# A change to a kernel

A Trainium2 kernel in raw Bass. Each change is traced through the code before it is run; then its result is given, and at the end why.

## The inputs

From the reference program:

~~~python
kernel_name = 'mk_sandwich_d1_jaxref_r8_d1d55c'
~~~

The reference program's inputs, by name, type and shape:

~~~text
L0_attn_x: float32 [4, 1024, 128]
L0_attn_W_dq: float32 [128, 32]
L0_attn_W_uq: float32 [32, 128]
L0_attn_W_dkv: float32 [128, 32]
L0_attn_W_uk: float32 [32, 128]
L0_attn_W_uv: float32 [32, 128]
L0_attn_W_o: float32 [128, 128]
L0_ffn_wqkv: float32 [2, 128, 1536]
L0_ffn_q_scale: float32 [2, 64]
L0_ffn_k_scale: float32 [2, 64]
L0_ffn_wo: float32 [2, 512, 128]
L0_ffn_ln_g: float32 [2, 128]
L0_ffn_ln_b: float32 [2, 128]
L0_ffn_w1: float32 [2, 128, 682]
L0_ffn_b1: float32 [2, 682]
L0_ffn_w2: float32 [2, 341, 128]
L0_ffn_b2: float32 [2, 128]
~~~

## The kernel

This version passes the check below. Parts that the changes do not touch are left out, as marked.

~~~python
import math
from contextlib import ExitStack
import numpy as np
import concourse.bass as bass
from concourse import mybir
F32 = mybir.dt.float32
BF16 = mybir.dt.bfloat16
ALU = mybir.AluOpType
ACT = mybir.ActivationFunctionType
AX = mybir.AxisListType
B, S, D = 4, 1024, 128
P = 128
NT = B * S // P
TB = S // P
NCH = NT // 4
# ... lines 16 to 29 left out
DEPTH, HEADS, DH, WIN = 2, 8, 64, 64
# ... lines 31 to 33 left out
HID = int(D * 4 * 2 / 3)
HC = 114
HCS = [HC, HC, HID - 2 * HC]
def ge(eng, sem, count):
    if isinstance(count, int) and count <= 0:
        return
    eng.wait_ge(sem, count)
def carry_wait(dve, sb):
    dve.memset(sb["spare"], 0.0)
def load_half(sp, io, sb, b, g, half):
    into = sb["stack_in"][half][g]
    q_src = io["q_parts"][b, half, g].rearrange("a d j n -> (a d) (j n)").unsqueeze(1).broadcast_to((3 * DK, 3, HG * 512))
    k_src = io["k_parts"][b, half, g].rearrange("d r j n -> (d r) (j n)").unsqueeze(0).broadcast_to((3, 3 * DK, HG * 512))
    sp.dma_start(sb["qs"][0:ROWS, g, half, :, :], q_src).then_inc(into, 16)
    sp.dma_start(sb["ks"][0:ROWS, g, half, :, :], k_src).then_inc(into, 16)
def load_group(sp, io, sb, b, g):
    for half in range(2):
        load_half(sp, io, sb, b, g, half)
def send_parts(sp, io, sb, c):
    pair, half, place, parts_out = c // 2, c % 2, c % PARTS, sb["parts_out"]
# ... lines 54 to 65 left out
    def tile(name, shape, dt=F32):
        nonlocal at
        t = nc.alloc_sbuf_tensor_at(name, shape, dt, offset=at)
        at += -(-math.prod(shape[1:]) * (2 if dt is BF16 else 4) // 32) * 32
        return t
    return tile
def project(nc, io, sb):
    with ExitStack() as ctx:
        tile = shelf(nc, sb["arena"] + PROB_AT)
        def sem(name):
            return ctx.enter_context(nc.semaphore(name))
# ... lines 77 to 88 left out
        psT = ctx.enter_context(nc.psum_tensor("p_psT", [P, 2, 512], F32))
# ... lines 90 to 92 left out
        x_in = [sem("x_first"), sem("x_second"), sem("x_third"), sem("x_fourth"), sem("x_rest")]
        w_in, shift_done = sem("w_in"), sem("shift_done")
        stats_done, mean_done, var_done, rstd_done = sem("stats_done"), sem("mean_done"), sem("var_done"), sem("rstd_done")
        xn_done, xnT_done, xnT_copied = sem("xn_done"), sem("xnT_done"), sem("xnT_copied")
        down_turned, down_copied, w_done = sem("down_turned"), sem("down_copied"), sem("w_done")
        qk_done, v_done, v_copied = sem("qk_done"), sem("v_done"), sem("v_copied")
        hi_done, rem1_done, mid_done, parts_done = sem("hi_done"), sem("rem1_done"), sem("mid_done"), sem("parts_done")
        parts_out = sb["parts_out"]
        ones_set, w_copied = sem("ones_set"), sem("w_copied")
# ... lines 102 to 161 left out
        def _(pool):
            pool.memset(sb["mhalf"], -0.5).then_inc(ones_set, 1)
            pool.memset(sb["eps"], EPS).then_inc(ones_set, 1)
            pool.memset(sb["v_flat"], 1.0).then_inc(ones_set, 1)
            def powers(c, par):
                pool.wait_ge(mean_done, c + 1)
                at_least(pool, xn_done, 0, c, -1)
                pool.tensor_tensor(ve[:, par, :], mv[:, par, :, 1], sb["eps"][:, 0:4], ALU.add).then_inc(var_done, 1)
                pool.wait_ge(var_done, c + 1)
                pool.tensor_tensor(rstd[:, par, :], ve[:, par, :], sb["mhalf"][:, 0:4], ALU.pow).then_inc(rstd_done, 1)
# ... lines 172 to 178 left out
        def _(dve):
            def mean(c, par):
                if c < 5:
                    dve.wait_ge(x_in[c], 16)
                for t in range(4):
                    i = dve.bn_stats(stats[:, par, t, :], sb["x"][:, c * 4 + t, :])
                i.then_inc(stats_done, 1)
                dve.wait_ge(stats_done, c + 1)
                at_least(dve, shift_done, 0, c, -1)
                at_least(dve, rstd_done, 0, c, -1)
                carry_wait(dve, sb)
                for t in range(4):
                    i = dve.bn_aggr(mv[:, par, t, :], stats[:, par, t, :])
                i.then_inc(mean_done, 1)
            def shifts(c, par):
                dve.wait_ge(rstd_done, c + 1)
                at_least(dve, xn_done, 0, c, -1)
                dve.scalar_tensor_tensor(out=shift[:, par, :], in0=mv[:, par, :, 0], scalar=-1.0, in1=rstd[:, par, :],
                                         op0=ALU.mult, op1=ALU.mult).then_inc(shift_done, 1)
            def remainder(c, par):
                for w in range(2):
                    dve.wait_ge(hi_done, 2 * c + w + 1)
                    dve.tensor_tensor(rem[:, par, w, :], psQK[:, w, :], parts[c % PARTS][:, w, 0, :], ALU.subtract).then_inc(rem1_done, 1)
            def low(c, par, w):
                place = c % PARTS
                dve.wait_ge(mid_done, 2 * c + w + 1)
                dve.tensor_tensor(parts[place][:, w, 2, :], rem[:, par, w, :], parts[place][:, w, 1, :], ALU.subtract).then_inc(parts_done, 1)
# ... lines 206 to 337 left out
def at_least(eng, sem, base, t, k):
    if isinstance(t, int) and t + k <= 0:
        return
    eng.wait_ge(sem, base + t + k)
W_PIECES = 4
W_LOADS = 16 * (1 + 2 * DEPTH + W_PIECES)
LATE_LOADS = 16 * (1 + DEPTH)
# ... lines 345 to 347 left out
def load_scales(sp, io, sb):
    for l in range(DEPTH):
        for w, name in ((0, "q_scale"), (1, "k_scale")):
            sp.dma_start(sb["scales"][:, l, w, :], io[name][l:l + 1, :].broadcast_to((P, DH))).then_inc(sb["w_in"], 16)
def load_qkv_piece(sp, io, sb, piece):
    n = DEPTH * 3 * INNER // W_PIECES
    l, first = piece * n // (3 * INNER), piece * n % (3 * INNER)
    sp.dma_start(sb["wqkv"][:, piece * n:(piece + 1) * n], io["wqkv"][l][:, first:first + n]).then_inc(sb["w_in"], 16)
def load_late_weights(sp, io, sb):
    loads = [(sb["mask_w"], io["c_mask_w"])]
    for l in range(DEPTH):
# ... lines 359 to 361 left out
def load_mlp_weights(nc, sp, io, sb, layer):
    w_in, w2, b1 = sb["f_in"], sb["w2"], sb["b1"]
    sp.dma_start(sb["w1"], io["w1"][layer]).then_inc(w_in, 16)
    w2_l = io["w2"][layer]
    sp.dma_start(w2[:, 0:2, :], w2_l[0:2 * HC, :].rearrange("(c p) n -> p c n", p=HC)).then_inc(w_in, 16)
    sp.dma_start(w2[0:HCS[2], 2, :], w2_l[2 * HC:HID, :]).then_inc(w_in, 16)
# ... lines 368 to 377 left out
def attend_and_layers(nc, io, sb):
    with ExitStack() as ctx:
        def early(name, shape, dt=F32):
            return ctx.enter_context(nc.sbuf_tensor(name, shape, dt))
        def sem(name):
            return ctx.enter_context(nc.semaphore(name))
# ... lines 384 to 397 left out
        wqkv = tile("w_wqkv", [P, DEPTH * 3 * INNER])
        v = [tile(f"w_v{r}_", [P, INNER]) for r in range(2)]
        scales = tile("w_scales", [P, DEPTH, 2, DH])
# ... lines 401 to 403 left out
        tile = shelf(nc, arena + QS_AT)
        cos, sin = tile("w_cos", [P, TB, 2, DH]), tile("w_sin", [P, TB, 2, DH])
        raw = tile("w_raw", [P, 2, 2 * INNER])
        wo, mask_w = tile("w_wo", [P, DEPTH * 4 * D]), tile("w_mask", [P, TB, P], BF16)
        v += [tile("w_v2_", [P, INNER])]
        w_prob = tile("w_prob", [P, 2, 2, 4, P])
        tile = shelf(nc, arena + KS_AT)
        t1, rot = tile("w_t1", [P, 2, 2 * INNER]), tile("w_rot", [P, 2, 2 * INNER])
        vb = [tile(f"w_vb{r}_", [P, INNER]) for r in range(4)]
        qT, w_oT = tile("w_qT", [P, 2, 4, P]), tile("w_oT", [P, 4, P])
        v += [tile("w_v3_", [P, INNER])]
        tile = shelf(nc, arena + V_AT)
        sq, t2 = tile("w_sq", [P, 2 * INNER]), tile("w_t2", [P, 2 * INNER])
        hT = [tile("w_hT0", [P, P + 1])] + hT
        tile = shelf(nc, arena + V_AT + 9216)
        w1, w2 = tile("f_w1", [P, 2 * HID]), tile("f_w2", [HC, 3, D])
        b1, b2 = tile("f_b1", [HC, 2, 3]), tile("f_b2", [P, D])
        lg, lb = tile("f_lg", [P, 1]), tile("f_lb", [P, 1])
        shift, carry_m = tile("f_shift", [P, P]), tile("f_carry", [P, P])
        f_stats, f_mv = tile("f_stats", [P, 2, 4, 2, 6]), tile("f_mv", [P, 2, 4, 2])
# ... lines 424 to 429 stand in the diff
        last = tile("f_last", [P, NCH + 1, WIN])
        ss, ssm, rn = early("w_ss", [P, 2, 16, 2]), early("w_ssm", [P, 2, 24]), early("w_rn", [P, 2, 24])
        bias = early("w_bias", [P, 2, HEADS])
        den, rden = early("w_den", [P, 2, HEADS]), early("w_rden", [P, 2, HEADS])
        spent = sb["o_tok"].rearrange("p t n -> p (t n)")
        act_t = spent[0:HC, 0:6 * 512].rearrange("p (r m n) -> p r m n", r=2, m=3)
        hn = spent[:, 6 * 512:8 * 512].rearrange("p (r t n) -> p r t n", r=2, t=4)
        yn = raw[:, :, :].rearrange("p r (t n) -> p r t n", n=D)[:, :, 0:4, :]
        sb["wqkv"], sb["scales"], sb["wo"], sb["mask_w"] = wqkv[:, :], scales[:, :, :, :], wo[:, :], mask_w[:, :, :]
        sb["w1"], sb["w2"], sb["b1"], sb["b2"] = w1[:, :], w2[:, :, :], b1[:, :, :], b2[:, :]
        sb["lg"], sb["lb"], sb["shift"], sb["carry_m"] = lg[:, :], lb[:, :], shift[:, :], carry_m[:, :]
        with ExitStack() as banks:
            psM = banks.enter_context(nc.psum_tensor("a_psM", [P, MRING, 512], F32))
            psE = banks.enter_context(nc.psum_tensor("a_psE", [P, NRING, 512], F32))
        psEb = psE[:, :, :].bitcast(BF16)
        psQK = ctx.enter_context(nc.psum_tensor("w_psQK", [P, 2, 512], F32))
        psT0 = ctx.enter_context(nc.psum_tensor("w_psT0_", [P, 512], F32))
        psV = ctx.enter_context(nc.psum_tensor("w_psV", [P, 512], F32))
        psS = ctx.enter_context(nc.psum_tensor("w_psS", [P, 2, 512], F32))
        psT1 = ctx.enter_context(nc.psum_tensor("w_psT1_", [P, 512], F32))
        psO = ctx.enter_context(nc.psum_tensor("psO", [P, 512], F32))
# ... lines 451 to 453 left out
        psY = [psT[1], psO[:, :]]
        stack_in, nm_in = sb["stack_in"], [sem("nm_in_a"), sem("nm_in_b")]
        m_ready, m_read = sem("m_ready"), sem("m_read")
        e_ready, e_read = sem("e_ready"), sem("e_read")
        masked, av_done, o_copied, rec_done = sem("masked"), sem("av_done"), sem("o_copied"), sem("rec_done")
        nm_merged, nm_step, nm_parts = sem("nm_merged"), sem("nm_step"), sem("nm_parts")
        m_o_done, m_o_copied = sem("m_o_done"), sem("m_o_copied")
        m_stats_done, m_mean_done = [sem("m_stats_a"), sem("m_stats_x")], [sem("m_mean_a"), sem("m_mean_x")]
        m_var_done, m_rstd_done = [sem("m_var_a"), sem("m_var_x")], [sem("m_rstd_a"), sem("m_rstd_x")]
        m_shift_done = [sem("m_shift_a"), sem("m_shift_x")]
        an_done, x1_done, xf_done = sem("m_an_done"), sem("m_x1_done"), sem("m_xf_done")
        w_in, late_in, tab_in, tables, zeroed = sb["w_in"], sb["late_in"], sem("w_tab_in"), sem("w_tables"), sem("w_zeroed")
        vb_in = [sem(f"w_vb_in{r}") for r in range(4)]
        xT_done, hT_copied, carried = sem("w_xT_done"), sem("w_hT_copied"), sem("w_carried")
        qk_done, v_done, sq_done, ss_done, ssm_done, rn_done = (sem("w_" + x) for x in ("qk_done", "v_done", "sq_done", "ss_done", "ssm_done", "rn_done"))
        v_copied, raw_done, t1_done, t2_done, rot_done, unit_done = (sem("w_" + x) for x in ("v_copied", "raw_done", "t1_done", "t2_done", "rot_done", "unit_done"))
        qkT_done, qT_copied, kT_copied = sem("w_qkT_done"), sem("w_qT_copied"), sem("w_kT_copied")
        s_done, bias_done, exp_done = sem("w_s_done"), sem("w_bias_done"), sem("w_exp_done")
        rden_done, prob_done = sem("w_rden_done"), sem("w_prob_done")
        pT_done, pT_copied = [sem("w_pT_done0"), sem("w_pT_done1")], [sem("w_pT_copied0"), sem("w_pT_copied1")]
        lav_done, oT_copied, y_done, xw_done = sem("w_av_done"), sem("w_oT_copied"), sem("w_y_done"), sem("w_xf_done")
        f_in, last_set = sb["f_in"], sem("f_last_set")
        shifted, f_stats_done, f_mean_done, f_var_done, f_rstd_done = (sem("f_" + x) for x in ("shifted", "stats_done", "mean_done", "var_done", "rstd_done"))
        hn_done, hnT_done, f_hT_done, u_done, gate_done, act_done = (sem("f_" + x) for x in ("hn_done", "hnT_done", "hT_done", "u_done", "gate_done", "act_done"))
# ... lines 478 to 483 stand in the diff
        GROUPS = range(NSTAGE * NGR)
        MIX_NORMS = (3, 7)
        def send_maxima(queue, s, half):
            queue.wait_ge(e_read, E_SLOT["n", s, half] + 1)
            cols = slice(512 * half, 512 * half + 512)
            queue.dma_start(qs[ROWS:KROWS, s % NG, half, :, :], nmT[:, s % 2, cols].unsqueeze(1).broadcast_to((NM, HG, 512))).then_inc(nm_in[half], 16)
        @block.sync
        def _(sp):
            def spread_v(T):
                r = T % 4
                sp.wait_ge(v_copied, T + 1)
                ge(sp, lav_done, 2 * T - 4)
                sp.dma_start(vb[r][WIN:P, :], v[r][0:WIN, :]).then_inc(vb_in[r], 16)
                sp.dma_start(vb[(r + 1) % 4][0:WIN, :], v[r][WIN:P, :]).then_inc(vb_in[r], 16)
            def load_tables():
                sp.dma_start(cos[:, :, :, :], io["c_cos"]).then_inc(tab_in, 16)
                sp.dma_start(sin[:, :, :, :], io["c_sin"]).then_inc(tab_in, 16)
            for c in (2, 3):
                send_parts(sp, io, sb, c)
            for half in range(2):
# ... lines 504 to 521 left out
                    load_output_weights(sp, io, sb)
                if 1 <= e < 3:
                    for c in (2 * e + 2, 2 * e + 3):
                        send_parts(sp, io, sb, c)
                if e == 3:
                    for place in range(PARTS):
                        sp.wait_ge(sb["parts_out"][place], 16 * 6 * (1 + (place < NCH - PARTS)))
                    load_scales(sp, io, sb)
                if 4 <= e < 4 + W_PIECES:
                    load_qkv_piece(sp, io, sb, e - 4)
            sp.wait_ge(av_done, (NSTAGE - 1) * NGR)
            load_late_weights(sp, io, sb)
            for half in range(2):
                sp.wait_ge(nm_in[half], 16 * NSTAGE)
            sp.wait_ge(zeroed, 4)
            for T in range(DEPTH * NT):
                if T > 0 and T % NT == 0:
                    sp.wait_ge(t1_done, T)
                    sp.wait_ge(t2_done, T)
                    load_tables()
                if T % NT == 8:
# ... lines 543 to 552 stand in the diff
                s, (i, j, kc) = u // NMU, MAX_UNITS[u % NMU]
                g, r = s % NG, max_slot(u)
                if u % NMU in (0, NM_A):
                    pe.wait_ge(stack_in[u % NMU // NM_A][g], 32 * (s // NG + 1))
                n = min(512, (i + 1) * P - 512 * kc)
                share = max_share(u)
                at = u % share * n
                if u % share == 0:
                    ge(pe, m_read, r - MRING + 1)
                if LEAD <= u < LEAD + 3 * FAST and u % 2 == 0:
                    pe.matmul(psM[:, m_bank(r), at:at + P], sb["ident"], sb["x"][:, 0, :], start=True, stop=True)
                mm = pe.matmul(psM[:, m_bank(r), at:at + n], qs[0:ROWS, g, i // 4, j, i % 4 * P:(i % 4 + 1) * P], ks[0:ROWS, g, kc, j, 0:n],
                               start=True, stop=True)
                if u % share == share - 1:
                    mm.then_inc(m_ready, 1)
            def score(G, j):
                e, (qc, kt) = G // NGR, EXP_GROUPS[G % NGR]
                g, r = e % NG, E_SLOT["s", G, j]
                q0 = max(512 * qc, kt * P)
                w = 512 * (qc + 1) - q0
                if kt == 0 and j == 0:
# ... lines 574 to 644 left out
            def turn_x(T):
                layer, t = T // NT, T % NT
                ge(pe, xm_done, NCH * (layer - 1) + t // 4 + 1)
# ... lines 648 to 658 left out
                pe.transpose(out, sb["xf"][:, T % NT, :], sb["ident"]).then_inc(xT_done, 1)
# ... lines 660 to 675 left out
            def turn_qk(T):
# ... lines 677 to 680 left out
                if layer > 0 and t == 0:
                    pe.wait_ge(xm_done, NCH * layer - 1)
# ... lines 683 to 718 left out
            def block_values(T, b):
                r = T % 4
                pe.wait_ge(pT_copied[b], T + 1)
                if b == 0:
                    if T == 0:
                        pe.wait_ge(m_o_copied, 3)
                    if T % NT == 0:
                        ge(pe, xm_done, T // NT * NCH)
# ... lines 727 to 779 left out
            def shift_half(C):
# ... lines 781 to 788 left out
                pe.matmul(h, shift[:, :], sb["xf"][:, 4 * c:4 * c + 4, WIN:D], start=True, stop=False, skip_group_check=True)
                pe.matmul(h[:, 0, :], carry_m[:, :], last[:, c, :], start=False, stop=False, skip_group_check=True)
                pe.matmul(h[:, 1:4, :], carry_m[:, :], sb["xf"][:, 4 * c:4 * c + 3, WIN:D], start=False, stop=True, skip_group_check=True).then_inc(shifted, 1)
# ... lines 792 to 799 left out
            def up(C):
                layer, c = C // NCH, C % NCH
                pe.wait_ge(f_hT_done, C + 1)
                n = 0
                for m in range(3):
                    for w in (1, 0):
                        if c == 0 and n < 2:
                            pe.wait_ge(exp_done, 2 * (layer + 1) * NT - 1 + n)
                        if c == 0 and n == 2:
                            pe.wait_ge(pT_copied[0], (layer + 1) * NT)
                        ge(pe, gate_done if (n - 3) % 2 == 0 else act_done, 3 * C + (n - 3) // 2 + 1)
                        M = HCS[m]
                        pe.matmul(psU[n % 3][0:M, :], w1[:, w * HID + m * HC:w * HID + m * HC + M], f_hT[:, C % 2, :],
                                  start=True, stop=True).then_inc(u_done, 1)
                        n += 1
            def down(C):
                layer, c = C // NCH, C % NCH
                p = C % 2
                pe.wait_ge(act_done, 3 * C + 3)
                ge(pe, xm_done, C - 1)
                if c == 0:
                    pe.wait_ge(pT_copied[1], (layer + 1) * NT)
# ... lines 822 to 831 stand in the diff
                    pe.wait_ge(m_read, M_TAIL)
                    turn_x(0)
                if G == LAST_G - 11:
                    pe.wait_ge(w_in, W_LOADS)
                    turn_x(1)
                    project_qk(0, (0,))
                if G == LAST_G - 10:
                    project_qk(0, (1,))
                if G == LAST_G - 9:
                    project_v(0)
                if G == LAST_G - 6:
                    pe.wait_ge(m_read, M_TAIL + 1)
                    turn_x(2)
                    project_qk(1, (0,))
                if G == LAST_G - 5:
                    project_qk(1, (1,))
                if G == LAST_G - 4:
                    project_v(1)
                if G == LAST_G - 2:
                    pe.wait_ge(m_read, M_TAIL + 2)
# ... lines 852 to 889 left out
            for layer in range(DEPTH):
# ... lines 891 to 918 left out
                if layer + 1 < DEPTH:
# ... lines 920 to 933 left out
        def _(act):
# ... lines 935 to 986 left out
            def layers_input(b, h):
                act.wait_ge(m_shift_done[1], b + 1)
                for t in range(4):
                    n = TB * b + 4 * h + t
                    i = act.activation(sb["xf"][:, n, :], sb["x"][:, n, :], ACT.Identity, scale=rstd_of(1, b, h, t), bias=m_shift[:, 1, h, t:t + 1])
# ... lines 992 to 1080 left out
            def gelu(C, m):
                M = HCS[m]
                act.wait_ge(u_done, 6 * C + 2 * m + 1)
                ge(act, act_done, 3 * C + m - 2)
                act.activation(gate[0:M, m, :], psU[2 * m % 3][0:M, :], ACT.Gelu, bias=b1[0:M, 1, m:m + 1]).then_inc(gate_done, 1)
            def normal_y(c):
# ... lines 1087 to 1089 left out
                for t in range(4):
                    i = act.activation(yn[:, p, t, :], sb["xf"][:, 4 * c + t, :], ACT.Identity, scale=l_rstd[:, p, t:t + 1], bias=l_shift[:, p, t:t + 1])
# ... lines 1092 to 1110 left out
            copy_outputs(NSTAGE - 1, 1)
            squares(2)
            for layer in range(DEPTH):
                C0, T0 = layer * NCH, (layer + 1) * NT
                final = layer + 1 == DEPTH
                for s in range(1 if layer == 0 else 0, NT + 1):
                    window_slot(layer, s)
                act.wait_ge(f_in, (layer + 1) * MLP_LOADS)
                affine(C0)
                copy_pT(T0 - 1)
                affine(C0 + 1)
                for m in range(3):
                    gelu(C0, m)
                copy_oT(T0 - 1)
                for c in range(2, NCH):
                    affine(C0 + c)
                    for m in range(3):
                        gelu(C0 + c - 1, m)
                    if final and c >= 4:
                        normal_y(c - 4)
# ... lines 1131 to 1137 stand in the diff
                    copy_hT(T0 + 1)
                    copy_raw(T0)
                    gelu(C0 + NCH - 1, 0)
                    squares(T0)
                    gelu(C0 + NCH - 1, 1)
                    gelu(C0 + NCH - 1, 2)
        @block.gpsimd
        def _(pool):
            def mask(G):
                p = prob[G % NPROB][:, :, 0:P]
                pool.wait_ge(e_read, E_SLOT["s", G, HG - 1] + 1)
                pool.affine_select(p, p, [[0, HG], [1, P]], ALU.is_ge, 0.0, base=0, channel_multiplier=-1).then_inc(masked, 1)
            def cut_maxima(s, half):
                step = (2 * s + half) * 3
                tiles = slice(4 * half, 4 * half + 4)
                whole = nm[:, s % 2, 0, tiles, :].rearrange("p i j -> p (i j)")
                part = [nmp[:, s % 2, tiles, :, a].rearrange("p i j -> p (i j)") for a in range(3)]
                if half == 0:
                    pool.wait_ge(m_read, max_slot(s * NMU + NM_A - 1) + 1)
                else:
# ... lines 1158 to 1162 left out
                pool.tensor_tensor(nmr[:, half, :], whole, part[0], ALU.subtract).then_inc(nm_step, 1)
# ... lines 1164 to 1166 left out
                pool.tensor_tensor(part[2], nmr[:, half, :], part[1], ALU.subtract).then_inc(nm_parts, 1)
            def add_a(b, h):
                pool.wait_ge(an_done, 2 * b + h + 1)
                x = sb["x"][:, TB * b + 4 * h:TB * b + 4 * h + 4, :]
                pool.tensor_tensor(x, x, attn[:, h, :, :], ALU.add).then_inc(x1_done, 1)
            def powers_m(w, b):
# ... lines 1173 to 1175 left out
                pool.tensor_tensor(ve, var, sb["eps"][:, 0:8], ALU.add).then_inc(m_var_done[w], 1)
                pool.wait_ge(m_var_done[w], b + 1)
                pool.tensor_tensor(m_rstd[:, w, :, :].rearrange("p h t -> p (h t)"), ve, sb["mhalf"][:, 0:8], ALU.pow).then_inc(m_rstd_done[w], 1)
            def rotate(T):
# ... lines 1180 to 1182 left out
                for half in range(2):
                    for w in range(2):
                        tab = sin[:, T % TB, w, half * 32:half * 32 + 32].unsqueeze(1).broadcast_to((P, HEADS, 32))
                        i = pool.tensor_tensor(out[:, w, :, half, :], src[:, w, :, 1 - half, :], tab, ALU.mult)
# ... lines 1187 to 1190 left out
                pool.tensor_tensor(rot[:, T % 2, :], t1[:, T % 2, :], t2[:, :], ALU.add).then_inc(rot_done, 1)
            def norms(T):
# ... lines 1193 to 1199 left out
                pool.tensor_tensor(rn[:, T % 2, 0:n], ssm[:, T % 2, 0:n], sb["mhalf"][:, 0:n], ALU.pow).then_inc(rn_done, 1)
            def tables_of(layer):
                pool.wait_ge(tab_in, 32 * (layer + 1))
                for w in range(2):
                    sc = sb["scales"][:, layer:layer + 1, w, :].broadcast_to((P, TB, DH))
                    pool.tensor_tensor(cos[:, :, w, :], cos[:, :, w, :], sc, ALU.mult).then_inc(tables, 1)
                    for half in range(2):
                        sc = sb["scales"][:, layer:layer + 1, w, 32 - 32 * half:64 - 32 * half].broadcast_to((P, TB, 32))
                        part = slice(32 * half, 32 * half + 32)
                        pool.tensor_tensor(sin[:, :, w, part], sin[:, :, w, part], sc, ALU.mult).then_inc(tables, 1)
            def powers(C):
                p = C % 2
                pool.wait_ge(f_mean_done, C + 1)
                ge(pool, hn_done, C - 1)
                pool.tensor_tensor(f_ve[:, p, :], f_mv[:, p, :, 1], sb["eps"][:, 0:4], ALU.add).then_inc(f_var_done, 1)
                pool.wait_ge(f_var_done, C + 1)
                pool.tensor_tensor(f_rstd[:, p, :], f_ve[:, p, :], sb["mhalf"][:, 0:4], ALU.pow).then_inc(f_rstd_done, 1)
            def add_b2(C):
                c = C % NCH
                pool.wait_ge(hn_done, C + 1)
                xs = sb["xf"][:, 4 * c:4 * c + 4, :]
                pool.tensor_tensor(xs, xs, b2[:, :].unsqueeze(1).broadcast_to((P, 4, D)), ALU.add).then_inc(b2_added, 1)
            def powers_y(c):
                p = c % 2
                pool.wait_ge(l_mean_done, c + 1)
                ge(pool, yn_done, c - 1)
# ... lines 1226 to 1231 stand in the diff
                pool.tensor_tensor(xs, yn[:, c % 2, :, :], xs, ALU.add).then_inc(out_done, 1)
            cut_maxima(0, 0)
            cut_maxima(0, 1)
            for G in GROUPS:
                e, n = G // NGR, G % NGR
                qc, kt = EXP_GROUPS[n]
                if kt >= 4 * qc:
                    mask(G)
                if n == 2 and e + 1 < NSTAGE:
                    cut_maxima(e + 1, 0)
                if n == 9 and e + 1 < NSTAGE:
                    cut_maxima(e + 1, 1)
                for b in range(B - 1):
                    for h in range(2):
                        if project_group(b, 1) + 5 + 2 * h == G:
                            add_a(b, h)
                    for w in range(2):
                        if project_group(b, 1) + 2 + 12 * w == G:
                            powers_m(w, b)
                if G == LAST_G - 8:
# ... lines 1252 to 1254 left out
                if G == LAST_G:
                    norms(1)
            for layer in range(DEPTH):
                C0 = layer * NCH
                final = layer + 1 == DEPTH
                if layer > 0:
                    pool.wait_ge(tables, layer * 6 + 6)
                for T in range(layer * NT if layer > 0 else 2, layer * NT + NT):
                    norms(T)
                    rotate(T)
                pool.wait_ge(f_in, (layer + 1) * MLP_LOADS)
                for c in range(NCH):
                    powers(C0 + c)
                    if c > 0:
                        add_b2(C0 + c - 1)
                    if not final and c == 4:
                        tables_of(layer + 1)
                    if final and c >= 4:
                        powers_y(c - 4)
                    if final and c >= 5:
# ... lines 1275 to 1284 stand in the diff
            def maximum(u):
                s, (i, j, kc) = u // NMU, MAX_UNITS[u % NMU]
                r = max_slot(u)
                n = min(512, (i + 1) * P - 512 * kc)
                if s > 1 and u % NMU in (0, NM_A):
                    dve.wait_ge(nm_parts, 2 * (s - 2) + (u % NMU == NM_A) + 1)
                share = max_share(u)
                at = u % share * n
                if u % share == 0:
                    dve.wait_ge(m_ready, r + 1)
                scores, low = psM[:, m_bank(r), at:at + n], nm[:, s % 2, kc, i, j:j + 1]
                if kc == i // 4:
                    d = dve.tensor_tensor_reduce(scores, scores, sb["mask_q"][:, 512 - n:512], -1.0, -3.0 * NEG, ALU.add, ALU.min, low)
                else:
                    d = dve.tensor_reduce(low, scores, AX.X, ALU.max, negate=True)
                if u % share == share - 1:
                    d.then_inc(m_read, 1)
            def merge(s):
                dve.wait_ge(m_read, max_slot(s * NMU + NMU - 1) + 1)
                low = nm[:, s % 2, 0, 4:TB, :]
                dve.tensor_tensor(low, low, nm[:, s % 2, 1, 4:TB, :], ALU.min).then_inc(nm_merged, 1)
            def outputs(e, qc):
# ... lines 1307 to 1313 left out
                dve.tensor_tensor(out, ps[:, :, :, 0:DK], rec[:, qc, :, :].unsqueeze(3).broadcast_to((P, 4, HG, DK)), ALU.mult).then_inc(m_read, 1)
            def shift_m(w, b):
# ... lines 1316 to 1322 left out
                dve.scalar_tensor_tensor(out=m_shift[:, w, :, :], in0=m_mv[:, w, :, :, 0], scalar=-1.0, in1=rstd,
                                         op0=ALU.mult, op1=ALU.mult).then_inc(m_shift_done[w], 1)
            def moments_m(w, b, h, source):
                for t in range(4):
                    i = dve.bn_stats(m_stats[:, w, h, t, :], source(t))
# ... lines 1328 to 1330 left out
                carry_wait(dve, sb)
                for t in range(4):
                    i = dve.bn_aggr(m_mv[:, w, h, t, :], m_stats[:, w, h, t, :])
# ... lines 1334 to 1340 left out
            def add_a(b, h):
                dve.wait_ge(an_done, 2 * b + h + 1)
                x = sb["x"][:, TB * b + 4 * h:TB * b + 4 * h + 4, :]
                dve.tensor_tensor(x, x, attn[:, h, :, :], ALU.add).then_inc(x1_done, 1)
# ... lines 1345 to 1357 left out
            def carry(T):
# ... lines 1359 to 1361 left out
                dve.tensor_scalar(hT[p][WIN:P, 0:1], hT[1 - p][WIN:P, P:P + 1], sb["carry"][WIN:P, T % TB:T % TB + 1], None,
                                  ALU.mult).then_inc(carried, 1)
            def sums(T):
                dve.wait_ge(sq_done, T + 1)
                dve.tensor_reduce(ss[:, T % 2, :, 0], sq[:, :].rearrange("p (h d) -> p h d", d=DH), AX.X, ALU.add).then_inc(ss_done, 1)
                dve.wait_ge(ss_done, T + 1)
                ge(dve, rn_done, T - 1)
                if T in MIX_NORMS:
                    w = MIX_NORMS.index(T)
                    dve.wait_ge(m_mean_done[w], 2 * B)
                    dve.tensor_tensor(ssm[:, T % 2, 16:24].rearrange("p (h t) -> p h t", h=2), m_mv[:, w, :, :, 1],
                                      sb["eps"][:, 0:8].rearrange("p (h t) -> p h t", h=2), ALU.add).then_inc(m_var_done[w], 1)
                dve.tensor_reduce(ssm[:, T % 2, 0:16], ss[:, T % 2, :, :], AX.X, ALU.max).then_inc(ssm_done, 1)
            def cosines(T):
# ... lines 1376 to 1379 left out
                dve.tensor_tensor(t1[:, T % 2, :].rearrange("p (w h d) -> p w h d", w=2, d=DH), psQK[:, :, :].rearrange("p w (h d) -> p w h d", d=DH),
                                  cos[:, T % TB, :, :].unsqueeze(2).broadcast_to((P, 2, HEADS, DH)), ALU.mult).then_inc(t1_done, 1)
            def normalise(T):
# ... lines 1383 to 1385 left out
                dve.tensor_tensor(both, both, rn[:, T % 2, 0:16].unsqueeze(2).broadcast_to((P, 16, DH)), ALU.mult).then_inc(unit_done, 1)
# ... lines 1387 to 1399 left out
            def divide(T):
# ... lines 1401 to 1405 left out
                dve.tensor_tensor(pr, pr, rden[:, p, :].unsqueeze(2).broadcast_to((P, HEADS, P)), ALU.mult).then_inc(prob_done, 1)
            def residual(T):
                dve.wait_ge(y_done, T + 1)
                t = T % NT
                dve.tensor_tensor(sb["xf"][:, t, :], sb["xf"][:, t, :], psO[:, 0:P], ALU.add).then_inc(xw_done, 1)
# ... lines 1411 to 1446 left out
            def set_last(layer):
# ... lines 1448 to 1450 left out
                src = sb["xf"].rearrange("p (b u t) n -> p b u t n", b=B, u=2)[:, :, 0, 3, WIN:D]
                dst = last[:, 0:NCH, :].rearrange("p (b u) n -> p b u n", u=2)[:, :, 1, :]
                dve.tensor_copy(dst, src).then_inc(last_set, 1)
            def statistics(C):
                p, c = C % 2, C % NCH
                dve.wait_ge(shifted, C + 1)
                for t in range(4):
                    dve.bn_stats(f_stats[:, p, t, 0, :], sb["xf"][:, 4 * c + t, 0:WIN])
                    i = dve.bn_stats(f_stats[:, p, t, 1, :], psH[:, p, t * WIN:(t + 1) * WIN])
                i.then_inc(f_stats_done, 1)
                dve.wait_ge(f_stats_done, C + 1)
                carry_wait(dve, sb)
                for t in range(4):
                    i = dve.bn_aggr(f_mv[:, p, t, :], f_stats[:, p, t, :, :].rearrange("p a b -> p (a b)"))
                i.then_inc(f_mean_done, 1)
            def norm(C):
# ... lines 1467 to 1469 left out
                for t in range(4):
                    dve.tensor_scalar(hn[:, p, t, 0:WIN], sb["xf"][:, 4 * c + t, 0:WIN], f_mv[:, p, t, 0:1], f_rstd[:, p, t:t + 1], ALU.subtract, ALU.mult)
                    i = dve.tensor_scalar(hn[:, p, t, WIN:D], psH[:, p, t * WIN:(t + 1) * WIN], f_mv[:, p, t, 0:1], f_rstd[:, p, t:t + 1], ALU.subtract, ALU.mult)
                i.then_inc(hn_done, 1)
            def gated(C, m):
                p = C % 2
                M = HCS[m]
                dve.wait_ge(u_done, 6 * C + 2 * m + 2)
                dve.wait_ge(gate_done, 3 * C + m + 1)
                if m == 0:
                    ge(dve, m_done, C - 1)
                dve.scalar_tensor_tensor(out=act_t[0:M, p, m, :], in0=psU[(2 * m + 1) % 3][0:M, :], scalar=b1[0:M, 0, m:m + 1],
                                         in1=gate[0:M, m, :], op0=ALU.add, op1=ALU.mult).then_inc(act_done, 1)
            def residual_m(C):
                c = C % NCH
                xs = sb["xf"][:, 4 * c:4 * c + 4, :]
                dve.wait_ge(m_done, C + 1)
                dve.wait_ge(b2_added, C + 1)
                dve.tensor_tensor(xs, xs, psY[C % 2].rearrange("p (t n) -> p t n", t=4), ALU.add).then_inc(xm_done, 1)
            def moments_y(c):
                p = c % 2
                dve.wait_ge(xm_done, (DEPTH - 1) * NCH + c + 1)
                for t in range(4):
                    i = dve.bn_stats(l_stats[:, p, t, :], sb["xf"][:, 4 * c + t, :])
                i.then_inc(l_stats_done, 1)
                dve.wait_ge(l_stats_done, c + 1)
                ge(dve, l_shift_done, c - 1)
                carry_wait(dve, sb)
# ... lines 1498 to 1503 stand in the diff
                ge(dve, yn_done, c - 1)
                dve.scalar_tensor_tensor(out=l_shift[:, p, :], in0=l_mv[:, p, :, 0], scalar=-1.0, in1=l_rstd[:, p, :],
                                         op0=ALU.mult, op1=ALU.mult).then_inc(l_shift_done, 1)
            def copy_hT(T):
                dve.wait_ge(xT_done, T + 1)
                ge(dve, v_done, T - 1)
                ge(dve, carried, T)
                dve.tensor_copy(hT[T % 2][0:WIN, 0:P], psT[0][0:WIN, 0:P])
                dve.tensor_copy(hT[T % 2][WIN:P, 1:P + 1], psT[0][WIN:P, 0:P]).then_inc(hT_copied, 1)
            def copy_raw(T):
                dve.wait_ge(qk_done, 2 * T + 2)
                dve.tensor_copy(raw[:, T % 2, :].rearrange("p (w n) -> p w n", w=2), psQK[:, :, :]).then_inc(raw_done, 1)
            def squares(T):
                dve.wait_ge(raw_done, T + 1)
                ge(dve, ss_done, T)
                dve.tensor_tensor(sq[:, :], raw[:, T % 2, :], raw[:, T % 2, :], ALU.mult).then_inc(sq_done, 1)
            def copy_v(T):
                dve.wait_ge(v_done, T + 1)
                dve.tensor_copy(v[T][:, :], psV[:, :]).then_inc(v_copied, 1)
            def rotate(T):
# ... lines 1524 to 1526 left out
                for half in range(2):
                    for w in range(2):
                        tab = sin[:, T % TB, w, half * 32:half * 32 + 32].unsqueeze(1).broadcast_to((P, HEADS, 32))
                        i = dve.tensor_tensor(out[:, w, :, half, :], src[:, w, :, 1 - half, :], tab, ALU.mult)
# ... lines 1531 to 1533 left out
                dve.tensor_tensor(rot[:, T % 2, :], t1[:, T % 2, :], t2[:, :], ALU.add).then_inc(rot_done, 1)
            def scale_tables():
                dve.wait_ge(tab_in, 32)
                for w in range(2):
                    sc = sb["scales"][:, 0:1, w, :].broadcast_to((P, TB, DH))
                    dve.tensor_tensor(cos[:, :, w, :], cos[:, :, w, :], sc, ALU.mult).then_inc(tables, 1)
                    for half in range(2):
                        sc = sb["scales"][:, 0:1, w, 32 - 32 * half:64 - 32 * half].broadcast_to((P, TB, 32))
                        part = slice(32 * half, 32 * half + 32)
                        dve.tensor_tensor(sin[:, :, w, part], sin[:, :, w, part], sc, ALU.mult).then_inc(tables, 1)
# ... lines 1544 to 1593 left out
            for layer in range(DEPTH):
                C0, T0 = layer * NCH, (layer + 1) * NT
                final = layer + 1 == DEPTH
# ... lines 1597 to 1609 left out
                for m in range(3):
                    gated(C0, m)
                norm(C0 + 2)
                residual_m(C0)
                statistics(C0 + 3)
                residual(T0 - 1)
                for m in range(3):
                    gated(C0 + 1, m)
                norm(C0 + 3)
                for c in range(4, NCH + 1):
                    residual_m(C0 + c - 3)
                    if c < NCH:
                        statistics(C0 + c)
                    if final and c >= 5:
                        shift_y(c - 5)
                    for m in range(3):
                        gated(C0 + c - 2, m)
                    if c < NCH:
                        norm(C0 + c)
                    if final:
                        moments_y(c - 4)
# ... lines 1631 to 1645 stand in the diff
                    carry(T0 + 1)
                    cosines(T0)
                    gated(C0 + NCH - 1, 0)
                    sums(T0)
                    gated(C0 + NCH - 1, 1)
                    gated(C0 + NCH - 1, 2)
                    residual_m(C0 + NCH - 1)
def latent_attention_and_window_layers(nc, io):
    io["q_parts"] = nc.dram_tensor("q_parts", (B, 2, NG, 3, DK, HG, 512), BF16).ap()
    io["k_parts"] = nc.dram_tensor("k_parts", (B, 2, NG, DK, 3, HG, 512), BF16).ap()
    with ExitStack() as ctx:
        def tile(name, shape, dt=F32):
            return ctx.enter_context(nc.sbuf_tensor(name, shape, dt))
        sb = {
            "x": tile("x_sb", [P, NT, D])[:, :, :],
            "ident": tile("ident", [P, P])[:, :],
            "ident_b": tile("ident_b", [P, P], BF16)[:, :],
            "mhalf": tile("mhalf", [P, 24])[:, :],
            "eps": tile("eps", [P, 16])[:, :],
            "spare": tile("spare", [P, 1])[:, :],
# ... lines 1666 to 1670 left out
        sb["xf"] = tile("xf_sb", [P, NT, D])[:, :, :]
# ... lines 1672 to 1681 left out
        sb["w_in"], sb["late_in"] = ctx.enter_context(nc.semaphore("w_w_in")), ctx.enter_context(nc.semaphore("w_late_in"))
        sb["f_in"], sb["wo_in"] = ctx.enter_context(nc.semaphore("f_w_in")), ctx.enter_context(nc.semaphore("m_wo_in"))
        sb["parts_out"] = [ctx.enter_context(nc.semaphore(f"parts_out{par}")) for par in range(PARTS)]
        sb["stack_in"] = [[ctx.enter_context(nc.semaphore(f"stack_in{half}_{g}")) for g in range(NG)] for half in range(2)]
# ... lines 1686 to 1704 left out
    half = np.arange(0, DH, 2, dtype=f)
# ... lines 1706 to 1718 left out
_INS = {"x": "L0_attn_x", "W_dq": "L0_attn_W_dq", "W_uq": "L0_attn_W_uq", "W_dkv": "L0_attn_W_dkv",
        "W_uk": "L0_attn_W_uk", "W_uv": "L0_attn_W_uv", "W_o": "L0_attn_W_o", "wqkv": "L0_ffn_wqkv",
        "q_scale": "L0_ffn_q_scale", "k_scale": "L0_ffn_k_scale", "wo": "L0_ffn_wo", "ln_g": "L0_ffn_ln_g",
        "ln_b": "L0_ffn_ln_b", "w1": "L0_ffn_w1", "b1": "L0_ffn_b1", "w2": "L0_ffn_w2", "b2": "L0_ffn_b2"}
# ... lines 1723 to 1735 left out
~~~

## The check

Each version is built for the chip and then run in the instruction-level simulator with its race detector on. The run must end, and the outputs must be finite and agree with the reference within bounds. A version can fail by a data race, a semaphore race, a deadlock, NaN or inf, wrong values, a read of memory that it has not written, or a refusal by the build. The simulator fills memory that was never written with NaN and refuses most reads of bytes that still belong to an earlier tile. The race detector takes semaphore waits and drains, with what follows from them, as order. Queue order serves between TensorE's matmuls and transposes, except in the row-tile case below; on another engine it does not order a compute instruction's write after an earlier compute instruction's read, whatever the distance. It also counts as data races, when nothing orders them, two engines on one PSUM bank and 32-partition quadrant, reads included; two matmuls from different row tiles of one tiling mode into one bank and quadrant; and two Pool instructions in which different Q7 cores both read or both write the same 16 partitions, the cores being counted from each operand's start partition. A wait on an engine's compute instruction covers its earlier compute instructions. Most reads of SBUF or PSUM bytes last written under another tensor's name are refused, padding included.

## Change 1, to the kernel above

~~~diff
--- before.py
+++ after.py
@@ -424,6 +424,7 @@
         f_ve, f_rstd = tile("f_ve", [P, 2, 4]), tile("f_rstd", [P, 2, 4])
         l_stats, l_mv = tile("l_stats", [P, 2, 4, 6]), tile("l_mv", [P, 2, 4, 2])
         l_ve, l_rstd, l_shift = tile("l_ve", [P, 2, 4]), tile("l_rstd", [P, 2, 4]), tile("l_shift", [P, 2, 4])
+        end_stats, end_mv, end_ve, end_rstd = tile("end_stats", [P, 4, 6]), tile("end_mv", [P, 4, 2]), tile("end_ve", [P, 4]), tile("end_rstd", [P, 4])
         tile = shelf(nc, arena + PROB_AT)
         kT = tile("w_kT", [P, 2, 4, WIN + S])
         pT, f_hT = tile("w_pT", [P, 2, 4, P]), tile("f_hT", [P, 2, 512])
@@ -478,6 +479,7 @@
         m_done, b2_added, xm_done = sem("f_y_done"), sem("f_b2_added"), sem("f_xf_done")
         l_stats_done, l_mean_done, l_var_done, l_rstd_done, l_shift_done, yn_done, out_done = (sem("l_" + x) for x in ("stats_done", "mean_done", "var_done", "rstd_done", "shift_done", "yn_done", "y_done"))
         y_out = sem("l_y_out")
+        end_stats_done, end_mean_done, end_var_done, end_rstd_done, centred, half_done = (sem("end_" + x) for x in ("stats_done", "mean_done", "var_done", "rstd_done", "centred", "half_done"))
         MLP_LOADS = 16 * 14
         out_v = io["out"].rearrange("b (t p) c -> p (b t) c", p=P)
         block = ctx.enter_context(nc.Block())
@@ -543,10 +545,14 @@
                     ge(sp, xm_done, T // NT * NCH)
                     load_mlp_weights(nc, sp, io, sb, T // NT)
                 spread_v(T)
-            for c in range(NCH):
+            for c in range(NCH - 1):
                 sp.wait_ge(out_done, c + 1)
                 sp.dma_start(out_v[:, 4 * c:4 * c + 4, :], sb["x"][:, 4 * c:4 * c + 4, :]).then_inc(y_out, 16)
-            sp.wait_ge(y_out, 16 * NCH)
+            for half in range(2):
+                t0 = 4 * (NCH - 1) + 2 * half
+                sp.wait_ge(half_done, half + 1)
+                sp.dma_start(out_v[:, t0:t0 + 2, :], sb["x"][:, t0:t0 + 2, :]).then_inc(y_out, 16)
+            sp.wait_ge(y_out, 16 * (NCH + 1))
         @block.tensor
         def _(pe):
             def max_unit(u):
@@ -822,10 +828,16 @@
                 if c == 1:
                     pe.wait_ge(xw_done, (layer + 1) * NT)
                 for t in range(4):
+                    into = psY[p]
+                    if C == DEPTH * NCH - 1 and t >= 2:
+                        into = psY[1 - p]
+                        pe.wait_ge(xm_done, C)
                     for m in range(3):
                         M = HCS[m]
-                        i = pe.matmul(psY[p][:, t * P:(t + 1) * P], act_t[0:M, p, m, t * P:(t + 1) * P], w2[0:M, m, :],
+                        i = pe.matmul(into[:, t * P:(t + 1) * P], act_t[0:M, p, m, t * P:(t + 1) * P], w2[0:M, m, :],
                                       start=(m == 0), stop=(m == 2))
+                    if t == 1 and C == DEPTH * NCH - 1:
+                        i.then_inc(m_done, 1)
                 i.then_inc(m_done, 1)
             def window_head(G):
                 if G == LAST_G - 12:
@@ -1131,7 +1143,7 @@
                 if final:
                     for m in range(3):
                         gelu(C0 + NCH - 1, m)
-                    for c in range(NCH - 4, NCH):
+                    for c in range(NCH - 4, NCH - 1):
                         normal_y(c)
                 else:
                     copy_hT(T0)
@@ -1226,6 +1238,11 @@
                 pool.tensor_tensor(l_ve[:, p, :], l_mv[:, p, :, 1], sb["eps"][:, 0:4], ALU.add).then_inc(l_var_done, 1)
                 pool.wait_ge(l_var_done, c + 1)
                 pool.tensor_tensor(l_rstd[:, p, :], l_ve[:, p, :], sb["mhalf"][:, 0:4], ALU.pow).then_inc(l_rstd_done, 1)
+            def powers_end():
+                pool.wait_ge(end_mean_done, 1)
+                pool.tensor_tensor(end_ve[:, :], end_mv[:, :, 1], sb["eps"][:, 0:4], ALU.add).then_inc(end_var_done, 1)
+                pool.wait_ge(end_var_done, 1)
+                pool.tensor_tensor(end_rstd[:, :], end_ve[:, :], sb["mhalf"][:, 0:4], ALU.pow).then_inc(end_rstd_done, 1)
             def finish(c):
                 pool.wait_ge(yn_done, c + 1)
                 xs = sb["x"][:, 4 * c:4 * c + 4, :]
@@ -1275,10 +1292,11 @@
                         finish(c - 5)
                 add_b2(C0 + NCH - 1)
                 if final:
-                    for c in range(NCH - 4, NCH):
+                    for c in range(NCH - 4, NCH - 1):
                         powers_y(c)
                         finish(c - 1)
-                    finish(NCH - 1)
+                    powers_end()
+                    finish(NCH - 2)
         @block.vector
         def _(dve):
             dve.wait_ge(sb["const_in"], 48)
@@ -1498,6 +1516,38 @@
                 for t in range(4):
                     i = dve.bn_aggr(l_mv[:, p, t, :], l_stats[:, p, t, :])
                 i.then_inc(l_mean_done, 1)
+            def residual_end(half):
+                C, t0 = DEPTH * NCH - 1, 4 * (NCH - 1) + 2 * half
+                xs = sb["xf"][:, t0:t0 + 2, :]
+                dve.wait_ge(m_done, C + 1 + half)
+                dve.wait_ge(b2_added, C + 1)
+                dve.tensor_tensor(xs, xs, psY[(C + half) % 2][:, 256 * half:256 * half + 256].rearrange("p (t n) -> p t n", t=2), ALU.add).then_inc(xm_done, 1)
+            def statistics_end(half):
+                dve.wait_ge(xm_done, DEPTH * NCH + half)
+                for t in (2 * half, 2 * half + 1):
+                    i = dve.bn_stats(end_stats[:, t, :], sb["xf"][:, 4 * (NCH - 1) + t, :])
+                i.then_inc(end_stats_done, 1)
+            def aggregate_end():
+                dve.wait_ge(end_stats_done, 2)
+                carry_wait(dve, sb)
+                for t in range(4):
+                    i = dve.bn_aggr(end_mv[:, t, :], end_stats[:, t, :])
+                i.then_inc(end_mean_done, 1)
+            def centre_end():
+                dve.wait_ge(end_mean_done, 1)
+                for t in range(4):
+                    xs = sb["xf"][:, 4 * (NCH - 1) + t, :]
+                    i = dve.tensor_scalar(xs, xs, end_mv[:, t, 0:1], None, ALU.subtract)
+                i.then_inc(centred, 1)
+            def finish_end():
+                dve.wait_ge(centred, 1)
+                dve.wait_ge(end_rstd_done, 1)
+                for t in range(4):
+                    k = 4 * (NCH - 1) + t
+                    i = dve.scalar_tensor_tensor(out=sb["x"][:, k, :], in0=sb["xf"][:, k, :], scalar=end_rstd[:, t:t + 1],
+                                                 in1=sb["x"][:, k, :], op0=ALU.mult, op1=ALU.add)
+                    if t % 2 == 1:
+                        i.then_inc(half_done, 1)
             def shift_y(c):
                 p = c % 2
                 dve.wait_ge(l_rstd_done, c + 1)
@@ -1631,15 +1681,20 @@
                 if final:
                     residual_m(C0 + NCH - 2)
                     shift_y(NCH - 4)
-                    for m in range(3):
-                        gated(C0 + NCH - 1, m)
+                    gated(C0 + NCH - 1, 0)
                     moments_y(NCH - 3)
+                    gated(C0 + NCH - 1, 1)
+                    gated(C0 + NCH - 1, 2)
                     shift_y(NCH - 3)
                     moments_y(NCH - 2)
-                    residual_m(C0 + NCH - 1)
-                    moments_y(NCH - 1)
+                    residual_end(0)
+                    statistics_end(0)
                     shift_y(NCH - 2)
-                    shift_y(NCH - 1)
+                    residual_end(1)
+                    statistics_end(1)
+                    aggregate_end()
+                    centre_end()
+                    finish_end()
                 else:
                     carry(T0)
                     residual_m(C0 + NCH - 2)
~~~

### Trace

1. Hunks in order.
 - Tiles: `end_stats`, `end_mv`, `end_ve`, `end_rstd` appended to the shelf at `arena + V_AT + 9216`.
 - Semaphores: six `end_*` names.
 - SP: output DMAs for c 0..6, then two half chunks gated by `half_done`; final wait is `16 * (NCH + 1)`.
 - PE `down`: for C=15, t=2,3 go to `psY[1 - p]` after `xm_done`, with an extra `m_done` increment at t=1.
 - ACT: `normal_y(7)` dropped.
 - Pool: `powers_end` added; `powers_y(7)` and `finish(7)` dropped.
 - DVE: `residual_end`, `statistics_end`, `aggregate_end`, `centre_end`, `finish_end` replace `residual_m(15)`, `moments_y(7)`, `shift_y(7)`; `gated(15,1)` and `gated(15,2)` move after `moments_y(5)`.

2. Constants: NT=32, NCH=8, DEPTH=2, so C runs 0..15 and the last chunk holds tiles 28..31. HID=341, and `HCS` is 114, 114, 113.

3. Space. The new tiles take 96+32+32+32 = 192 bytes per partition. From `f_w1` on, the shelf holds 2752+1536+32+512+64+1024+384+64+64+192+64+96 = 6784 bytes, now 6976. The end moves from V_AT+16000 to V_AT+16192. The end of the V region is among omitted lines, so whether 192 bytes fit before a live neighbour cannot be formed. Nothing printed shows an overlap. Each new tile is written whole under its own name before any read: `bn_stats`, `bn_aggr`, then the Pool add and pow.

4. PE `down(15)`, p=1. It waits `act_done >= 48` and `xm_done >= 14`, the latter from `residual_m(13)`, the last reader of `psY[1]` (psO). t=0,1 write psO columns 0..255, and the t=1, m=2 matmul raises `m_done` to 16. For t=2,3, `pe.wait_ge(xm_done, C)` needs 15, from `residual_m(14)`, which read `psY[0]` (psT[1]). Could this wait hang? DVE issues `residual_m(14)` before every `gated(15, m)`, and `down(15)` follows those through `act_done` 48. It is already met. t=2,3 write psT[1] columns 256..511, and `m_done` becomes 17.

5. PSUM reads. `residual_end(0)` waits `m_done` 16 and reads `psY[15 % 2]` columns 0..255, which is psO; PE is then writing only psT[1], a different bank. `residual_end(1)` waits 17 and reads `psY[16 % 2]` columns 256..511, which is psT[1]. Columns and banks agree with the writes. The `start` flags clear bits per bank, as the Trainium skill's PSUM page says, but each t group finishes before the next starts, so no partial sum is lost.

6. `xf` tiles 28..31. Before `residual_end` writes, `b2_added >= 16` is waited. `add_b2(15)` follows `hn_done` 16, which covers `norm(15)` and `statistics(15)`; those followed `shifted` 16, covering the PE reads. `statistics_end(0)` waits `xm_done` 16 and `statistics_end(1)` waits 17, matching the increments after the fifteen earlier residuals.

7. `centre_end` writes `xf` in place. Does an earlier DVE read lack order? `bn_stats` reads are covered by `end_stats_done` 2, waited in `aggregate_end`; the increments sit on each half's last instruction, which covers its earlier ones. It also waits `end_mean_done` 1 before reading `end_mv[:, t, 0:1]`. Pool reads `end_mv[:, :, 1]` at the same time, but both only read. ACT's read of these tiles went away with `normal_y(7)`.

8. `finish_end` waits `centred` and `end_rstd_done`. The result is (xf - mean) * rstd + x, equal to the former normalised value plus `x`. `scalar_tensor_tensor` takes SBUF tensors and a [P,1] scalar, all starting at partition 0, so the quadrant hazard does not arise. The earlier ACT reads of `x` in `layers_input` produced `xf` and lie far back in the chain that reaches DVE through PE. `finish(7)`, the Pool writer of those tiles, is gone; Pool's other `finish` calls touch tiles 0..27.

9. Output. `half_done` rises after t=1 and t=3. The SP DMAs read tiles 28..29, then 30..31. While the first runs, DVE writes 30 and 31 only. `out_done` reaches 7 from `finish(0..6)`: c=5..7 of the loop give 0..2, the tail gives 3, 4, 5, and `finish(NCH - 2)` gives 6. `y_out` totals 16*(7+2) = 144 = `16 * (NCH + 1)`.

10. Deadlock trace on the DVE tail.
 - `shift_y(4)` needs `l_rstd_done` 5, from `powers_y(4)` after `add_b2(15)`; `norm(15)` is already done.
 - `gated(15,0)` frees the up(15) n=4 slot through `act_done` 46.
 - `moments_y(5)` needs `xm_done` 14 and `l_shift_done` 4, both present, so delaying `gated(15,1)` blocks nothing.
 - `gated(15,1)` and `gated(15,2)` wait on ACT gelus, which precede `normal_y(4)` in ACT's queue and need nothing later on DVE.
 - `shift_y(5)` needs `powers_y(5)`; Pool first passes `finish(3)`, which needs `yn_done` 4, and `normal_y(3)` sits in ACT's loop ahead of the last gelus.
 - `moments_y(6)` needs `xm_done` 15 and `l_shift_done` 5.
 - `residual_end(0)` needs only `down(15)` and `b2_added` 16.
 - `shift_y(6)` needs `powers_y(6)`, after `finish(4)`, whose `normal_y(4)` needs `l_shift_done` 5.

11. Pool's `powers_end` sits before `finish(6)`. It waits `end_mean_done`, which follows `shift_y(6)` on DVE; that needs `powers_y(6)`, already issued. `finish(6)` waits `yn_done` 7 from `normal_y(6)`, fed by `l_shift_done` 7. No cycle. Pool's add-to-pow dependence is held by `end_var_done` 1.

12. `l_stats` parity. `moments_y(6)` writes slot 0, last read by the `bn_aggr` of `moments_y(4)`. DVE's `shift_y(4)` had waited `l_rstd_done` 5, which follows `l_mean_done` 5. `moments_y(5)` is covered likewise by `shift_y(3)`. The relative order of these pairs is unchanged. `spare` is rewritten in `aggregate_end` after `shift_y(6)` waited past the previous aggregate.

13. Semaphores: `m_done` is raised only by PE and `xm_done` only by DVE, both in issue order with exact counts. The `end_*` semaphores have one producer engine each, and none is cleared in the printed lines.

14. Weighing. No fault found in order, counts, values or operands. The riskiest access is PE's write of the second half into psT[1] while chunk 14 was there, closed by `pe.wait_ge(xm_done, C)`. The remaining doubt is the unseen V-region size against 192 bytes. The forecast is that the check passes.

Verdict before the run: it passes the check (chance of passing: 88 in 100).

### Result

The version passed the check. It also gave the right result on a Trainium2 chip.

## Why change 1 passed

A near version failed with a data race:

~~~text
PsumBankConflict: PSUM bank conflict (core 0): DVE READ(psO) and the earlier PE WRITE(psO) both use PSUM bank 7, partitions 0-31, and nothing orders them: the earlier instruction is PE instruction #6865 and engine DVE is only synchronized with PE instructions through #6859.
Prior Instruction I-11540 :  PE Matmult out=[dt.float32@psO_set+384:[[512, 128], [1, 128]]] in=[dt.float32@f_w2_710_set+256:[[384, 113], [1, 128]], dt.float32@o_tok_set+2944:[[4096, 113], [1, 128]]] start_tensor_calc=False stop_tensor_calc=True tile_size=(128, 128) tile_position=(0, 0)  update:S[f_y_done]++1
[cut]
~~~

From that version to this one:

~~~diff
--- before.py
+++ after.py
@@ -829,7 +829,11 @@
                     pe.wait_ge(xw_done, (layer + 1) * NT)
                 for t in range(4):
+                    into = psY[p]
+                    if C == DEPTH * NCH - 1 and t >= 2:
+                        into = psY[1 - p]
+                        pe.wait_ge(xm_done, C)
                     for m in range(3):
                         M = HCS[m]
-                        i = pe.matmul(psY[p][:, t * P:(t + 1) * P], act_t[0:M, p, m, t * P:(t + 1) * P], w2[0:M, m, :],
+                        i = pe.matmul(into[:, t * P:(t + 1) * P], act_t[0:M, p, m, t * P:(t + 1) * P], w2[0:M, m, :],
                                       start=(m == 0), stop=(m == 2))
                     if t == 1 and C == DEPTH * NCH - 1:
@@ -1518,5 +1522,5 @@
                 dve.wait_ge(m_done, C + 1 + half)
                 dve.wait_ge(b2_added, C + 1)
-                dve.tensor_tensor(xs, xs, psY[C % 2][:, 256 * half:256 * half + 256].rearrange("p (t n) -> p t n", t=2), ALU.add).then_inc(xm_done, 1)
+                dve.tensor_tensor(xs, xs, psY[(C + half) % 2][:, 256 * half:256 * half + 256].rearrange("p (t n) -> p t n", t=2), ALU.add).then_inc(xm_done, 1)
             def statistics_end(half):
                 dve.wait_ge(xm_done, DEPTH * NCH + half)
~~~

The riskiest place is the last chunk's product, which DVE now starts reading after two of its four tiles. `residual_end(0)` waits for `m_done` 16, raised after t=1, while TensorE goes on with t=2 and t=3.

In the near version those later matmuls also wrote `psY[p]`, which is psO. The columns differ, but the bank does not. The message shows it: a DVE read of psO against a matmul at `psO_set+384`, the t=3 columns, which raises `f_y_done`, the semaphore behind `m_done`. DVE was synchronized only through an earlier matmul.

Here `into = psY[1 - p]` sends t=2,3 to `psT[1]`, and `psY[(C + half) % 2]` makes the second read follow. For C=15, half 0 reads psO columns 0 to 255 and half 1 reads `psT[1]` columns 256 to 511.

The borrowed bank still holds chunk 14 until `residual_m(14)` has read it, and `pe.wait_ge(xm_done, C)`, with C=15, states that this read comes before the new writes. The wait for `act_done` 48 at the head of `down(15)` already gives that order, because `residual_m(14)` comes before `gated(15, 2)` on DVE. The rule is stated by the message and by the Trainium skill's PSUM page: two engines on one bank and quadrant collide even at disjoint columns. This version also passed on a chip.

The trace in hindsight. The forecast was right, and steps 4 and 5 decided it: separate banks for the halves, and a wait for chunk 14's read.

Step 4 is right in "It is already met": DVE issues `residual_m(14)` before the `gated(15, m)` calls, and a wait on an engine's compute instruction covers its earlier compute instructions, so `act_done` 48 covers that read. The added wait is redundant as an order and cannot hang.

Step 10 is right that `norm(15)` comes first: `norm(C0 + c)` with c=7 is issued in the loop before the tail.

Step 3 left the V region's size open because its lines are left out; the pass settles that the 192 added bytes do no detected harm. Step 8's order of ACT's old `x` reads rested on left-out links, and the pass settles that too.

To carry over. When a change lets VectorE read part of a matmul result while TensorE still writes the rest, check that the two parts lie in different PSUM banks, not just different columns, and that the borrowed bank's earlier reader is waited for.
